# A change to a kernel

A Trainium2 kernel in raw Bass. Each change is traced through the code before it is run; then its result is given, and at the end why.

## The inputs

From the reference program:

~~~python
kernel_name = 'mk_gnn_preln_d1_gnn_r8_4d08a3'
_drawn_inputs = setup_inputs
def setup_inputs(seed: int=0):
    np.random.seed(seed)
    _w = jnp.asarray
    def _rec_inputs():
        import jax
        import jax.numpy as jnp
        _gk = jax.random.key(seed)
        x = -0.000202 + 1 * jax.random.normal(jax.random.fold_in(_gk, 1), (12500, 64), jnp.float32)
        src = jax.random.randint(jax.random.fold_in(_gk, 2), (400000,), 0, 12500, jnp.int32)
        dst = jax.random.randint(jax.random.fold_in(_gk, 3), (400000,), 0, 12500, jnp.int32)
        _o = jnp.argsort(dst, stable=True)
        src = src[_o]
        dst = dst[_o]
        edge_attr_32 = -5.16925e-05 + 1.00005 * jax.random.normal(jax.random.fold_in(_gk, 12), (400000, 32), jnp.float32)
        return (x, src, dst, edge_attr_32)
    x, src, dst, edge_attr_32 = _rec_inputs()
    def _L0_gnn_setup():
        import jax, jax.numpy as jnp
        import numpy as np
        N_NODES = 12500
        N_EDGES = 400000
        EDGE_OUT = 32
        HID = 128
        NODE_OUT = 64
        N_GRAPHS = 16
        key = jax.random.key(seed)
        ks = jax.random.split(key, 9)
        x = jax.random.normal(ks[0], (N_NODES, 64), dtype=jnp.float32)
        edge_index = jax.random.randint(ks[1], (2, N_EDGES), 0, N_NODES, dtype=jnp.int64)
        edge_attr = jax.random.normal(ks[2], (N_EDGES, EDGE_OUT), dtype=jnp.float32)
        u = jax.random.normal(ks[3], (N_GRAPHS, 1), dtype=jnp.float32)
        batch = jnp.sort(jax.random.randint(ks[4], (N_NODES,), 0, N_GRAPHS, dtype=jnp.int64))
        d_in = 3 * EDGE_OUT + 1
        W1 = jax.random.normal(ks[5], (d_in, HID), dtype=jnp.float32) / np.sqrt(d_in)
        b1 = jnp.zeros((HID,), dtype=jnp.float32)
        W2 = jax.random.normal(ks[6], (HID, NODE_OUT), dtype=jnp.float32) / np.sqrt(HID)
        b2 = jnp.zeros((NODE_OUT,), dtype=jnp.float32)
        return {'x': x, 'edge_index': edge_index, 'edge_attr': edge_attr, 'u': u, 'batch': batch, 'W1': W1, 'b1': b1, 'W2': W2, 'b2': b2}
    _L0_gnn_all = _L0_gnn_setup()
    _L0_gnn_in = {k: v for k, v in _L0_gnn_all.items() if k in ('u', 'W1', 'b1', 'W2', 'b2')}
    del _L0_gnn_all
    return {'x': x, 'src': src, 'dst': dst, 'edge_attr_32': edge_attr_32, 'L0_gnn_u': _L0_gnn_in['u'], 'L0_gnn_W1': _L0_gnn_in['W1'], 'L0_gnn_b1': _L0_gnn_in['b1'], 'L0_gnn_W2': _L0_gnn_in['W2'], 'L0_gnn_b2': _L0_gnn_in['b2']}
def setup_inputs(seed=0):
    import zlib
    import numpy as np
    out = dict(_drawn_inputs(seed))
    spreads = {'L0_gnn_b1': (0.0, 0.289), 'L0_gnn_b2': (0.0, 0.1)}
    factors = {'L0_gnn_u': 3.002}
    for name, (base, spread) in spreads.items():
        noise = np.random.default_rng([zlib.crc32(name.encode()), seed]).standard_normal(out[name].shape)
        drawn = base * np.exp(spread * noise) if base else spread * noise
        out[name] = jnp.asarray(drawn.astype(out[name].dtype))
    for name, factor in factors.items():
        out[name] = (out[name] * factor).astype(out[name].dtype)
    return out
~~~

## The kernel

This version passes the check below. Parts that the changes do not touch are left out, as marked.

~~~python
from contextlib import ExitStack
import numpy as np
import concourse.bass as bass
from concourse import mybir
FP32 = mybir.dt.float32
BF16 = mybir.dt.bfloat16
I32 = mybir.dt.int32
ALU = mybir.AluOpType
ACT = mybir.ActivationFunctionType
AXIS_X = mybir.AxisListType.X
FLT_MAX = float(np.finfo(np.float32).max)
SEGMENTS = [(3, 7, 1), (8, 11, 1), (73, 42, 3), (25, 22, 2), (9, 12, 1), (4, 8, 1), (3, 7, 1)]
FOLD_AT = [6, 20, 100]
BLOCKS = 98
PLANE = 128 * BLOCKS
BASE = [1 + sum(s[1] + 1 for s in SEGMENTS[:k]) for k in range(len(SEGMENTS) + 1)]
FILLS = 6
FILL_CHUNKS = 19
PLANES = BASE[1] + FILLS * FILL_CHUNKS
assert BASE[-1] <= PLANES
def build(nc, x, src, edge_attr, u, w1, b1, w2, b2, out, rows):
    P = 128
    EDGES, FEAT = edge_attr.shape
    NODES, NODE_OUT = x.shape
    HID = w1.shape[1]
    assert -(-NODES // P) == BLOCKS
    TILES = EDGES // P
    GROUP = 5
    GROUPS = 5
    CHUNK = GROUP * GROUPS
    SOON = 4 * CHUNK
    CHUNKS = TILES // CHUNK
    assert EDGES == P * CHUNK * CHUNKS
    G_ALL = CHUNKS * GROUPS
    SLOTS = 7
    COLS = SLOTS * FEAT
    ROUNDS = BLOCKS // (2 * SLOTS)
    HALVES = 2 * ROUNDS
    assert ROUNDS * 2 * SLOTS == BLOCKS
    CAT = 3 * FEAT
    FULL_P = NODES // BLOCKS
    REST = NODES - FULL_P * BLOCKS
    BANK_COLS = 512
    RING = 18
    LAG_OUT = 2
    LAG_STORE = 5
    EARLY_END, MIDDLE_END, LATE_END = 3, 11, 20
    EARLY, MIDDLE, REMAIN = [(z - a) * FILLS for a, z in ((1, EARLY_END), (EARLY_END, MIDDLE_END), (MIDDLE_END, LATE_END))]
    SEGS = len(SEGMENTS)
    LAST = SEGS - 1
    first = [sum(s[0] for s in SEGMENTS[:k]) for k in range(SEGS + 1)]
    assert first[SEGS] == CHUNKS
    ranks = [s[1] for s in SEGMENTS]
    parts = [s[2] for s in SEGMENTS]
    depth = [w // k for w, k in zip(ranks, parts)]
    assert all(d * k == w for d, k, w in zip(depth, parts, ranks)) and parts[LAST] == 1
    FOLDED_EARLY = len(FOLD_AT)
    for s in range(FOLDED_EARLY):
        assert FOLD_AT[s] >= first[s + 1] + 2 and FOLD_AT[s] + ROUNDS * parts[s] <= CHUNKS
        assert FOLD_AT[s] <= first[s + 1] + RING - 2
        assert all((c - FOLD_AT[s]) % parts[s] == 0 for c in first if FOLD_AT[s] < c < FOLD_AT[s] + ROUNDS * parts[s])
    assert LATE_END - 1 == FILL_CHUNKS and EARLY_END <= first[1] and MIDDLE_END <= first[2] and LATE_END <= first[3]
    assert BASE[1] + EARLY >= BASE[2] and BASE[1] + EARLY + MIDDLE >= BASE[3]
    DEPTH = max(depth)
    RANKS = max(ranks)
    def levels(n):
        out_levels = []
        while n > 1:
            out_levels.append((n // 2, n - n // 2))
            n -= n // 2
        return out_levels
    pair_base = [ROUNDS * sum(parts[:s]) for s in range(SEGS)]
    PAIRS = ROUNDS * sum(parts)
    last_steps = 1 + len(levels(depth[LAST]))
    pair_steps = [3 + d for d in depth[:LAST]] + [2 * last_steps]
    step_base = [1 + sum(ROUNDS * parts[j] * pair_steps[j] for j in range(s)) for s in range(SEGS + 1)]
    STEPS = step_base[SEGS] - 1
    HALF_LAST = depth[LAST] // 2
# ... lines 79 to 81 left out
    with ctx:
        def sb(name, shape, dt):
            return ctx.enter_context(nc.sbuf_tensor(name, shape, dt))
        def ps(name, shape, dt):
            return ctx.enter_context(nc.psum_tensor(name, shape, dt))
        def sem(name):
            return ctx.enter_context(nc.semaphore(name))
# ... lines 89 to 94 left out
        FILL = PLANE * FEAT // P // 2
        zeros = sb("zeros", [P, FILL], FP32)
        win = sb("win", [P, 2, DEPTH, COLS], FP32)
        raised = sb("raised", [P, 2, DEPTH, COLS], FP32)
        src_i = win[:, 0, :, :].rearrange("p r n -> p (r n)")[:, 0:TILES].bitcast(I32)
        owner = raised[:, 0, :, :].rearrange("p r n -> p (r n)")[:, 0:TILES]
        src_f = sb("src_f", [P, TILES], FP32)
        owner_2 = sb("owner_2", [P, TILES, 2], BF16)
        block_2 = sb("block_2", [P, TILES, 2], BF16)
        run_sum = sb("run_sum", [P, BLOCKS, FEAT], FP32)
        run_max = sb("run_max", [P, BLOCKS, FEAT], FP32)
# ... lines 106 to 110 left out
        earlier = lent[:, 1, :, :]
# ... lines 112 to 140 left out
        hidden = sb("hidden", [HID, SLOTS * P], FP32)
        LATE = 4
        late = sb("late", [P, LATE, SLOTS * NODE_OUT], FP32)
        paired = lent[:, :, :, :].rearrange("p k g m -> p (k g m)").bitcast(FP32)[:, 0:2 * HALF_LAST * COLS]\
            .rearrange("p (h r n) -> p h r n", h=2, r=HALF_LAST)
        start_ps = ps("start_ps", [P, BANK_COLS], FP32)
        hot_t_ps = ps("hot_t_ps", [P, 2 * BANK_COLS], BF16)
        same_ps = ps("same_ps", [P, 2 * BANK_COLS], FP32)
        place_ps = ps("place_ps", [P, 2 * BANK_COLS], FP32)
        peak_ps = ps("peak_ps", [P, BANK_COLS], FP32)
        misc_ps = ps("misc_ps", [P, BANK_COLS], FP32)
        count_ps = place_ps[:, BANK_COLS + P:BANK_COLS + P + BLOCKS]
        peak = peak_ps[:, 0:2 * COLS].rearrange("p (h n) -> p h n", h=2)
        evens = peak_ps[:, 2 * COLS:2 * COLS + P // 2]
        assert 2 * COLS + P // 2 <= BANK_COLS and DEPTH * SLOTS <= 128
        last_masks = [peak_ps[:, h * 128:h * 128 + depth[LAST] * SLOTS] for h in range(2)]
        assert depth[LAST] * SLOTS <= 128
        most_ps = place_ps[0:1, 2 * P:3 * P]
        src_soon = sem("src_soon")
        src_loaded = sem("src_loaded")
        weights_loaded = sem("weights_loaded")
        x_cleared = sem("x_cleared")
        x_loaded = sem("x_loaded")
        const_made = sem("const_made")
        const_cast = sem("const_cast")
        split_done = sem("split_done")
        owner_paired = sem("owner_paired")
        results_cleared = sem("results_cleared")
        first_filled = sem("first_filled")
        early_filled = sem("early_filled")
        middle_filled = sem("middle_filled")
        late_filled = sem("late_filled")
        hot_ready = sem("hot_ready")
        hot_transposed = sem("hot_transposed")
        hot_copied = sem("hot_copied")
        same_ready = sem("same_ready")
        earlier_ready = sem("earlier_ready")
        start_moved = sem("start_moved")
        start_copied = sem("start_copied")
        count_copied = sem("count_copied")
        count_turned = sem("count_turned")
        left_step = sem("left_step")
        place_ready = sem("place_ready")
        picked_sum = sem("picked_sum")
        rank_clamped = sem("rank_clamped")
        position_ready = sem("position_ready")
        edges_loaded = [sem(f"edges_loaded{k}") for k in range(GROUPS)]
        edges_sent = [sem(f"edges_sent{k}") for k in range(GROUPS)]
        group_begun = sem("group_begun")
        win_loaded = [sem(f"win_loaded{h}") for h in range(2)]
        unit_step = sem("unit_step")
        win_raised = sem("win_raised")
        pairs_added = sem("pairs_added")
        unit_summed = sem("unit_summed")
        sum_folded = sem("sum_folded")
# ... lines 196 to 216 left out
        PLACE_BANK = [0, 1, 0, 1, 0]
        PLACE_USER = [1, 3, 2, 2, 2]
        LAG_TRANSPOSE, LAG_SAME, LAG_EARLIER, LAG_PLACE = 1, 2, 3, 4
        BANK_TILES = BANK_COLS // P
        SPANS = [(0, 4), (4, SLOTS)]
        cat_banks = [same_ps[0:CAT, k * BANK_COLS:(k + 1) * BANK_COLS] for k in range(2)]
        hid_banks = [hot_t_ps[:, :].bitcast(FP32), start_ps[:, :]]
        side_sums = [misc_ps[:, h * 256:h * 256 + COLS] for h in range(2)]
        last_sums = [place_ps[:, h * BANK_COLS:h * BANK_COLS + COLS] for h in range(2)]
        X_SPANS = [(0, FULL_P // 16 * 16), (FULL_P // 16 * 16, FULL_P)]
        def blocks_of_rest(f):
            return max(0, min(SLOTS, REST - f * SLOTS))
        out_sems = [[sum(16 * (len(X_SPANS) + (blocks_of_rest(e) > 0)) for e in range(f + 1) if e % LATE == k)
                     for f in range(HALVES)] for k in range(LATE)]
        OUT_SEMS = [out_sems[k][HALVES - 1] for k in range(LATE)]
        def place_slot(j):
            return place_ps[:, PLACE_BANK[j] * BANK_COLS:PLACE_BANK[j] * BANK_COLS + P]
        def has(n, lag):
            return n is None or lag <= n < G_ALL + lag
        def placed_segment(n, s):
            return s if n is None else next(k for k in range(SEGS) if n - LAG_PLACE < first[k + 1] * GROUPS)
        def opens(n):
            return n is not None and n - LAG_PLACE in [c * GROUPS for c in first[0:SEGS]]
        def lands(q, at):
            return q * (16 + 32 * (CHUNKS - 1)) + (at * 32 + 16)
        def sent(q, s):
            return q * (CHUNKS * 16 * GROUP) + first[s + 1] * 16 * GROUP
        def end_register(eng, name):
            end = eng.alloc_register(name)
            eng.reg_mov(end, 1)
            return end
        def end_pass(eng, q, end):
            eng.wait_ge(passes_ready, q + 1)
            eng.sem_inc(pass_seen, 1)
            eng.reg_load(end, passes_i[0:1, 0:1])
            eng.wait_ge(pass_over, q + 1)
            eng.sem_inc(pass_seen, 1)
        def pair_at(s, q, r, j):
            return (s, q * PAIRS + (r * parts[s] + (pair_base[s] + j)), r * 2, j * depth[s],
                    q * STEPS + (r * (parts[s] * pair_steps[s]) + (step_base[s] + j * pair_steps[s])))
# ... lines 257 to 288 left out
        def load_half(eng, s, f, r, h):
            plane = BASE[s] + r
            part = rows[plane * PLANE:(plane + depth[s]) * PLANE, :]
            eng.dma_start(win[:, h, 0:depth[s], :],
                          part.rearrange("(w p b) f -> p w (b f)", p=P, b=BLOCKS)[:, :, bass.ds(f * COLS, COLS)])\
                .then_inc(win_loaded[h], 16)
        def run_folds(eng, q, fold, folds, begin_fold=None):
            for of in folds:
                if begin_fold is not None:
                    begin_fold(of)
                with eng.Fori(0, ROUNDS) as r:
                    for j in range(parts[of]):
                        fold(pair_at(of, q, r, j))
        block = ctx.enter_context(nc.Block())
        @block.sync
        def _(sp):
            end = end_register(sp, "sp_end")
            sp.dma_start(src_i[:, 0:SOON], src_view[:, 0:SOON]).then_inc(src_soon, 16)
            def fill(plane, done):
                sp.dma_start(rows[bass.ds(plane * PLANE, PLANE), :].rearrange("(p k b) f -> p k (b f)", p=P, k=2),
                             zeros[:, :].unsqueeze(1).to_broadcast([P, 2, FILL])).then_inc(done, 16)
            def load_group(c, at, k):
                sp.dma_start(edges[:, k, :], edge_view[:, bass.ds((at * CHUNK + k * GROUP) * FEAT, GROUP * FEAT)])\
                    .then_inc(edges_loaded[k], 16)
            sp.wait_ge(const_made, 1)
            with sp.Fori(0, end) as q:
                def load_x():
                    sp.wait_ge(x_cleared, q + 1)
                    for a, z in X_SPANS:
                        sp.dma_start(x_sb[a:z, :], x[a * BLOCKS:z * BLOCKS, :].rearrange("(p b) n -> p (b n)", b=BLOCKS))\
                            .then_inc(x_loaded, 16)
                    sp.dma_start(x_sb[FULL_P:FULL_P + 1, 0:REST * NODE_OUT],
                                 x[FULL_P * BLOCKS:NODES, :].rearrange("(p b) n -> p (b n)", b=REST)).then_inc(x_loaded, 16)
                def chunk(at, done):
                    c = q * CHUNKS + at
                    for k in range(GROUPS):
                        sp.wait_ge(edges_sent[k], c * (16 * GROUP))
                        load_group(c, at, k)
                        if done is not None:
                            fill(at * FILLS + (BASE[1] - FILLS + k), done)
                            if k == GROUPS - 1:
                                fill(at * FILLS + (BASE[1] - 1), done)
                        sp.wait_ge(position_ready, c * GROUPS + (k + 1))
                        sp.dma_start(position[:, k * GROUP:(k + 1) * GROUP],
                                     ahead[:, at % RING, k * GROUP:(k + 1) * GROUP]).then_inc(edges_loaded[k], 16)
                for r in range(ranks[0]):
                    fill(BASE[0] + r, first_filled)
                for k in range(GROUPS):
                    load_group(q * CHUNKS, 0, k)
                sp.dma_start(src_i[:, SOON:TILES], src_view[:, SOON:TILES]).then_inc(src_loaded, 16)
                for a, z, done in ((1, EARLY_END, early_filled), (EARLY_END, MIDDLE_END, middle_filled),
                                   (MIDDLE_END, LATE_END, late_filled), (LATE_END, first[3], None),
# ... lines 341 to 347 left out
                def load_last(f):
                    p = q * PAIRS + (pair_base[LAST] + f // 2)
                    sp.wait_ge(win_raised, p * 2 + (f % 2 + 1))
                    sp.wait_ge(unit_summed, p * 2 + (f % 2 + 1))
                    load_half(sp, LAST, f, 0, f % 2)
                def store(f):
# ... lines 354 to 361 left out
                    if rest > 0:
                        at = FULL_P * BLOCKS + f * SLOTS
                        sp.dma_start(out[at:at + rest, :].rearrange("(p b) n -> p (b n)", b=rest),
                                     late[FULL_P:FULL_P + 1, k, 0:rest * NODE_OUT]).then_inc(out_written[k], 16)
                for f in range(HALVES + LAG_STORE):
                    if f < HALVES:
# ... lines 368 to 375 left out
        def _(pool):
# ... lines 377 to 386 left out
            for s in range(SEGS):
                nc.gpsimd.memset(shift[:, s, :], float(BASE[s])).then_inc(const_made, 1)
            nc.gpsimd.memset(run_sum[:, :, :], 0.0)
            nc.gpsimd.memset(run_max[:, :, :], -FLT_MAX).then_inc(results_cleared, 1)
# ... lines 391 to 416 left out
        def _(pe):
# ... lines 418 to 421 left out
            with pe.Fori(0, end) as q:
                def transpose_tile(m, slot, j, begin):
                    if j == 0:
                        pe.wait_ge(hot_ready, m + 1)
                        if not begin:
                            pe.wait_ge(hot_copied, m)
                    last = nc.tensor.transpose(hot_t_ps[0:BLOCKS, j * P:(j + 1) * P],
                                               hot_block[:, slot * GROUP + j, :], ident_b[:, :])
                    if j == GROUP - 1:
                        last.then_inc(hot_transposed, 1)
                def match_tile(m, slot, j, begin):
                    if j == 0:
                        pe.wait_ge(hot_copied, m + 1)
                    if j in (0, BANK_TILES) and not begin:
                        pe.wait_ge(earlier_ready, m * 2 - (1 if j == 0 else 0))
                    hot = hot_block_t[:, slot, j * P:(j + 1) * P]
                    if j in (0, BANK_TILES):
# ... lines 439 to 446 left out
                def turn_counts(s):
                    pe.wait_ge(picked_sum, q * TILES + first[s + 1] * CHUNK)
                    nc.tensor.transpose(count_ps, seg_count[:, :], ident_f[0:BLOCKS, 0:BLOCKS])\
                        .then_inc(count_turned, 1)
                def open_segment(s):
                    if s > 0:
                        pe.wait_ge(count_copied, q * SEGS + s)
                    nc.tensor.matmul(start_ps[0:BLOCKS, 0:P], ident_f[0:BLOCKS, 0:BLOCKS], shift[:, s, :],
                                     start=True, stop=False, skip_group_check=True).then_inc(start_moved, 1)
                    if s > 0:
                        turn_counts(s - 1)
# ... lines 458 to 472 left out
                def step(c, at, n, g, s):
                    group = c * GROUPS + g
                    if has(n, LAG_PLACE) and opens(n):
                        open_segment(placed_segment(n, s))
                    fill = []
                    if has(n, LAG_TRANSPOSE):
                        fill += [(transpose_tile, LAG_TRANSPOSE, j) for j in range(GROUP)]
                    if has(n, LAG_SAME):
                        fill += [(match_tile, LAG_SAME, j) for j in range(GROUP)]
                    for j in range(GROUP):
                        if has(n, LAG_PLACE):
                            place_tile(group - LAG_PLACE, (g - LAG_PLACE) % GROUPS, j, n == LAG_PLACE,
                                       placed_segment(n, s) if opens(n) else 0)
                        for work, lag, k in fill[2 * j:2 * j + 2]:
                            work(group - lag, (g - lag) % GROUPS, k, n == lag)
                def sum_ranks(pair, h, a, z):
                    s, p, _, _, _ = pair
                    if a == 0:
                        pe.wait_ge(win_loaded[h], p * 16 + 16)
                        pe.wait_ge(sum_folded, p * 2 + (h + 2))
                    for r in range(a, z):
                        last = nc.tensor.matmul(side_sums[h], ident_f[:, :], win[:, h, r, :], start=(r == 0),
                                                stop=(r == depth[s] - 1))
                    if z == depth[s]:
                        last.then_inc(unit_summed, 1)
                def chunk(c, at, n, s, pair, wrapped):
                    for g in range(GROUPS):
                        step(c, at, None if n is None else n + g, g, s)
                        if pair is not None and g > 0:
                            half = depth[pair[0]] // 2
                            sum_ranks(pair, (g - 1) // 2, *((half, depth[pair[0]]), (0, half))[g % 2])
                def fold(pair):
                    s, p, _, _, _ = pair
                    for h in range(2):
                        pe.wait_ge(win_loaded[h], p * 16 + 16)
                        pe.wait_ge(sum_folded, p * 2 + (h + 1))
                        for r in range(depth[s]):
                            last = nc.tensor.matmul(last_sums[h], ident_f[:, :], win[:, h, r, :], start=(r == 0),
                                                    stop=(r == depth[s] - 1))
                        last.then_inc(unit_summed, 1)
# ... lines 513 to 519 left out
                def warm_up():
                    pe.wait_ge(sum_folded, q * (PAIRS * 2) + (pair_base[LAST] * 2 + 2))
                    pe.wait_ge(edges_sent[GROUPS - 1], q * (CHUNKS * 16 * GROUP) + CHUNKS * 16 * GROUP)
                    for _ in range(5):
                        nc.tensor.matmul(misc_ps[:, :], ident_f[:, :], zeros[:, 0:BANK_COLS], start=True, stop=True)
# ... lines 525 to 529 left out
                def sum_last(f):
                    h = f % 2
                    pe.wait_ge(pairs_added, q * HALVES + (f + 1))
                    pe.wait_ge(sum_folded, q * (PAIRS * 2) + (pair_base[LAST] * 2 + (2 if f < 2 else f + 1)))
                    if f >= 2:
                        pe.wait_ge(sums_added, q * HALVES + (f - 1))
                    for r in range(HALF_LAST):
                        last = nc.tensor.matmul(last_sums[h], ident_f[:, :], paired[:, h, r, :], start=(r == 0),
                                                stop=(r == depth[LAST] - HALF_LAST - 1))
                    for r in range(2 * HALF_LAST, depth[LAST]):
                        last = nc.tensor.matmul(last_sums[h], ident_f[:, :], win[:, h, r, :], start=False, stop=True)
                    last.then_inc(unit_summed, 1)
                def transpose_cat(f):
                    pe.wait_ge(sums_taken, q * HALVES + (f + 1))
                    pe.wait_ge(means_taken, q * HALVES + (f + 1))
                    pe.wait_ge(peaks_taken, q * HALVES + (f + 1))
                    if f > 0:
                        pe.wait_ge(cat_copied, q * (2 * HALVES) + 2 * f)
                    for k, (a, z) in enumerate(SPANS):
                        for b in range(a, z):
                            last = nc.tensor.transpose(cat_banks[k][:, (b - a) * P:(b - a + 1) * P],
                                                       cat[:, f % 2, b, :], ident_f[:, :])
                        last.then_inc(cat_transposed, 1)
                def sum_hidden(f):
                    for k, (a, z) in enumerate(SPANS):
                        pe.wait_ge(cat_copied, q * (2 * HALVES) + (2 * f + k + 1))
                        if f > 0:
                            pe.wait_ge(hidden_ready, q * (2 * HALVES) + (2 * f + k - 1))
                        nc.tensor.matmul(hid_banks[k][:, 0:(z - a) * P], w1_sb[:, :], cat_t[:, a * P:z * P],
                                         start=True, stop=True).then_inc(hidden_summed, 1)
                def sum_out(f):
                    if f > 0:
                        pe.wait_ge(out_added, q * HALVES + f)
                    for k, (a, z) in enumerate(SPANS):
                        pe.wait_ge(hidden_ready, q * (2 * HALVES) + (2 * f + k + 1))
                        for b in range(a, z):
                            last = nc.tensor.matmul(misc_ps[:, b * NODE_OUT:(b + 1) * NODE_OUT],
                                                    hidden[:, b * P:(b + 1) * P], w2_sb[:, :], start=True, stop=True)
                    last.then_inc(out_summed, 1)
# ... lines 569 to 577 left out
        def _(act):
            end = end_register(act, "act_end")
            act.dma_start(w1_sb[:, :], w1[0:CAT, :]).then_inc(weights_loaded, 16)
            act.dma_start(w1_u[:, :], w1[CAT, :].rearrange("(h o) -> h o", o=1)).then_inc(weights_loaded, 16)
            act.dma_start(b1_sb[:, :], b1.rearrange("(h o) -> h o", o=1)).then_inc(weights_loaded, 16)
            act.dma_start(u_sb[:, :], u[0:1, :].to_broadcast([HID, 1])).then_inc(weights_loaded, 16)
            act.dma_start(w2_sb[:, :], w2[:, :]).then_inc(weights_loaded, 16)
            act.dma_start(b2_sb[:, :], b2.rearrange("(o n) -> o n", o=1).to_broadcast([P, NODE_OUT]))\
                .then_inc(weights_loaded, 16)
            def pair_owners(done, a, z):
                act.wait_ge(split_done, done)
                nc.scalar.activation(owner_2[:, a:z, 0], owner[:, a:z], ACT.Copy).then_inc(owner_paired, 1)
                nc.scalar.activation(owner_2[:, a:z, 1], owner[:, a:z], ACT.Copy, bias=-1.0).then_inc(owner_paired, 1)
            pair_owners(3, 0, SOON)
            with act.Fori(0, end) as q:
                def copy_count(value):
                    act.wait_ge(start_moved, value)
                    nc.scalar.activation(seg_count[:, :], start_ps[0:BLOCKS, 0:P], ACT.Copy).then_inc(count_copied, 1)
                def copy_start(m, j, s, opening, begin):
                    if opening and s > 0:
                        copy_count(m * GROUP + (q * SEGS + s))
                    act.wait_ge(start_moved, m * GROUP + (q * SEGS + (s + j + 1)))
                    if not begin:
                        act.wait_ge(place_ready, m * GROUP + (j + 1 - GROUP))
                    nc.scalar.activation(start_sb[:, j, :], start_ps[0:BLOCKS, 0:P], ACT.Copy)\
                        .then_inc(start_copied, 1)
                def mark_earlier(m, slot, part):
                    a, z = ((0, BANK_TILES), (BANK_TILES, GROUP))[part]
                    act.wait_ge(same_ready, m * 2 + (part + 1))
                    nc.scalar.activation(earlier[:, slot, a * P:z * P], same_ps[:, a * P:z * P], ACT.Relu)\
                        .then_inc(earlier_ready, 1)
                def step(c, at, n, g, s):
                    group = c * GROUPS + g
                    slot = (g - LAG_TRANSPOSE) % GROUPS
                    for j in range(GROUP):
                        if has(n, LAG_PLACE):
                            copy_start(group - LAG_PLACE, j, placed_segment(n, s), j == 0 and opens(n), n == LAG_PLACE)
                        if j in (0, 1) and has(n, LAG_EARLIER):
                            mark_earlier(group - LAG_EARLIER, (g - LAG_EARLIER) % GROUPS, j)
                        if j == 3 and has(n, LAG_TRANSPOSE):
                            act.wait_ge(hot_transposed, group - LAG_TRANSPOSE + 1)
                            nc.scalar.activation(hot_block_t[:, slot, 0:2 * P], hot_t_ps[0:BLOCKS, 0:2 * P], ACT.Copy)
                    if has(n, LAG_TRANSPOSE):
                        nc.scalar.activation(hot_block_t[:, slot, 2 * P:], hot_t_ps[0:BLOCKS, 2 * P:GROUP * P], ACT.Copy)\
                            .then_inc(hot_copied, 1)
                def begin_fold(s):
                    for k in range(GROUPS):
                        act.wait_ge(edges_sent[k], sent(q, s))
                def load_pair(pair, h):
                    of, p, f, r, _ = pair
                    act.wait_ge(win_raised, p * 2 + (h + 1))
                    act.wait_ge(unit_summed, p * 2 + (h + 1))
                    load_half(act, of, f + h, r, h)
                def chunk(c, at, n, s, pair, wrapped):
                    for g in range(GROUPS):
                        if pair is not None and g < 2:
                            load_pair(pair, g)
                        step(c, at, None if n is None else n + g, g, s)
                    if n == GROUPS:
                        pair_owners(q * 5 + 8, SOON, TILES)
                def fold(pair):
                    for h in range(2):
                        load_pair(pair, h)
                run_chunks(act, q, chunk, begin_fold)
                for g in range(LAG_PLACE):
                    step(q * CHUNKS + CHUNKS, CHUNKS, G_ALL + g, g, LAST)
                copy_count(q * (TILES + SEGS) + TILES + SEGS)
                run_folds(act, q, fold, range(FOLDED_EARLY, LAST), begin_fold)
                act.wait_ge(mlp_prep, q * 4 + 4)
                def concatenate(f):
                    h = f % 2
                    act.wait_ge(sums_added, q * HALVES + (f + 1))
                    if f >= 2:
                        act.wait_ge(cat_transposed, q * (2 * HALVES) + (2 * f - 2))
                    nc.scalar.activation(cat[:, h, :, 0:FEAT], run_sum[:, f * SLOTS:(f + 1) * SLOTS, :], ACT.Copy)\
                        .then_inc(sums_taken, 1)
                def copy_cat(f):
                    for k, (a, z) in enumerate(SPANS):
                        act.wait_ge(cat_transposed, q * (2 * HALVES) + (2 * f + k + 1))
                        if f > 0:
                            act.wait_ge(hidden_summed, q * (2 * HALVES) + (2 * f + k - 1))
                        nc.scalar.activation(cat_t[:, a * P:z * P], cat_banks[k][:, 0:(z - a) * P], ACT.Copy)\
                            .then_inc(cat_copied, 1)
                def make_hidden(f):
                    if f > 0:
                        act.wait_ge(out_summed, q * HALVES + f)
                    for k, (a, z) in enumerate(SPANS):
                        act.wait_ge(hidden_summed, q * (2 * HALVES) + (2 * f + k + 1))
                        nc.scalar.activation(hidden[:, a * P:z * P], hid_banks[k][:, 0:(z - a) * P],
                                             ACT.Relu, bias=bias1[:, 0:1]).then_inc(hidden_ready, 1)
                for f in range(HALVES):
                    concatenate(f)
                    copy_cat(f)
                    make_hidden(f)
                end_pass(act, q, end)
        @block.vector
        def _(dve):
            end = end_register(dve, "dve_end")
            dve.wait_ge(const_made, 6)
            nc.vector.tensor_scalar(evens, iota_i[:, 0:P // 2], 2.0, None, ALU.mult).then_inc(const_cast, 1)
            nc.vector.tensor_copy(iota_f[:, :], iota_i[:, 0:RANKS]).then_inc(const_cast, 1)
            nc.vector.tensor_copy(later_b[:, :], later_f[:, :]).then_inc(const_cast, 1)
            nc.vector.tensor_copy(ident_b[:, :], ident_f[:, :]).then_inc(const_cast, 1)
            nc.vector.memset(turn[:, :], 1.0)
            nc.vector.memset(shift_all[:, :], 0.0)
            dve.sem_inc(win_raised, 2)
            dve.sem_inc(sum_folded, 2)
            dve.sem_inc(unit_step, 1)
            def split(done, a, z):
                nc.vector.tensor_copy(src_f[:, a:z], src_i[:, a:z]).then_inc(split_done, 1)
                dve.wait_ge(split_done, done + 1)
                nc.vector.tensor_scalar(src_i[:, a:z], src_f[:, a:z], -(BLOCKS - 1) / 2, 1.0 / BLOCKS, ALU.add, ALU.mult)\
                    .then_inc(split_done, 1)
                dve.wait_ge(split_done, done + 2)
                nc.vector.tensor_copy(owner[:, a:z], src_i[:, a:z]).then_inc(split_done, 1)
                dve.wait_ge(split_done, done + 3)
                nc.vector.scalar_tensor_tensor(block_2[:, a:z, 0], owner[:, a:z], -float(BLOCKS), src_f[:, a:z],
                                               ALU.mult, ALU.add).then_inc(split_done, 1)
                dve.wait_ge(split_done, done + 4)
                nc.vector.tensor_scalar(block_2[:, a:z, 1], block_2[:, a:z, 0], -1.0, None, ALU.add).then_inc(split_done, 1)
            dve.wait_ge(src_soon, 16)
            split(0, 0, SOON)
            dve.wait_ge(const_cast, 4)
            dve.wait_ge(split_done, 5)
            dve.wait_ge(owner_paired, 2)
            with dve.Fori(0, end) as q:
                def make_hot(hot, ids, values, at, a, z):
                    pairs = values // 2
                    return nc.vector.tensor_tensor(
                        hot[:, a:z, :].rearrange("p t (v w) -> p t v w", w=2),
                        ids[:, bass.ds(at * CHUNK + a, z - a), :].unsqueeze(2).to_broadcast([P, z - a, pairs, 2]),
                        evens[:, 0:pairs].unsqueeze(1).unsqueeze(3).to_broadcast([P, z - a, pairs, 2]), ALU.is_equal)
                def pick_rank(m, slot, j):
                    t = slot * GROUP + j
                    dve.wait_ge(place_ready, m * GROUP + (j + 1))
                    nc.vector.tensor_tensor_reduce(out=picked[:, j, :], in0=place_slot(j), in1=hot_owner[:, t, :],
                                                   scale=1.0, scalar=0.0, op0=ALU.mult, op1=ALU.add,
                                                   accum_out=rank_f[:, t:t + 1]).then_inc(picked_sum, 1)
                def make_positions(m, slot, c, at, s, direct, wrapped):
                    mine = slice(slot * GROUP, (slot + 1) * GROUP)
                    dve.wait_ge(picked_sum, m * GROUP + GROUP)
                    nc.vector.tensor_scalar(rank_c[:, mine], rank_f[:, mine], float(BASE[s] + ranks[s]),
                                            float(BASE[s] - 1), ALU.min, ALU.max).then_inc(rank_clamped, 1)
                    dve.wait_ge(rank_clamped, m + 1)
                    if wrapped:
                        dve.wait_ge(edges_sent[slot], c * (16 * GROUP) - (RING - 1) * 16 * GROUP)
                    place = position[:, mine] if direct else ahead[:, at % RING, mine]
                    nc.vector.scalar_tensor_tensor(place, rank_c[:, mine], float(PLANE),
                                                   src_f[:, bass.ds(at * CHUNK + slot * GROUP, GROUP)],
                                                   ALU.mult, ALU.add).then_inc(position_ready, 1)
                def take_counts(s):
                    done = q * (3 * SEGS) + 3 * s
                    dve.wait_ge(count_turned, q * SEGS + (s + 1))
                    nc.vector.tensor_scalar(left_t[:, s, :], count_ps, -float(BASE[s]), None, ALU.add).then_inc(left_step, 1)
                    dve.wait_ge(left_step, done + 1)
                    nc.vector.tensor_tensor(left_sum[:, :], left_sum[:, :], left_t[:, s, :], ALU.add)
                    nc.vector.reduce_max(most_s[:, :], left_t[:, s, :], axis=AXIS_X).then_inc(left_step, 1)
                    dve.wait_ge(left_step, done + 2)
                    nc.vector.scalar_tensor_tensor(most_p[:, :], most_s[:, :], -float(ranks[s]), most_p[:, :],
                                                   ALU.add, ALU.max).then_inc(left_step, 1)
                def step(c, at, n, g, s, wrapped):
                    group = c * GROUPS + g
                    mine = placed_segment(n, s)
                    if opens(n) and mine > 0:
                        take_counts(mine - 1)
                    for j in range(GROUP):
                        if has(n, LAG_PLACE):
                            pick_rank(group - LAG_PLACE, (g - LAG_PLACE) % GROUPS, j)
                        if j in (2, 3) and has(n, 0):
                            a, z = g * GROUP, (g + 1) * GROUP
                            if j == 2:
                                make_hot(hot_block, block_2, BLOCKS, at, a, z)
                            else:
                                make_hot(hot_owner, owner_2, P, at, a, z).then_inc(hot_ready, 1)
                    if has(n, LAG_PLACE):
                        make_positions(group - LAG_PLACE, (g - LAG_PLACE) % GROUPS, c - 1 if g < LAG_PLACE else c,
                                       at - 1 if g < LAG_PLACE else at, mine,
                                       n is not None and n < LAG_PLACE + GROUPS, wrapped)
                def raise_half(s, h, col, r, steps):
                    mask = peak_ps[:, h * 128:h * 128 + depth[s] * SLOTS].rearrange("p (r b) -> p r b", b=SLOTS)
# ... lines 758 to 763 left out
                    nc.vector.scalar_tensor_tensor(
                        raised[:, h, 0:depth[s], :].rearrange("p r (b f) -> p r b f", f=FEAT),
                        mask.unsqueeze(3).to_broadcast([P, depth[s], SLOTS, FEAT]), -FLT_MAX,
                        win[:, h, 0:depth[s], :].rearrange("p r (b f) -> p r b f", f=FEAT), ALU.mult, ALU.add)\
                        .then_inc(win_raised, 1)
                def take_ranks(s, steps, a, z):
                    if a == 0:
                        nc.vector.tensor_copy(peak, raised[:, :, 0, :]).then_inc(unit_step, 1)
                    for r in range(max(a, 1), z):
                        dve.wait_ge(unit_step, steps + (r + 2))
                        nc.vector.tensor_tensor(peak, raised[:, :, r, :], peak, ALU.max).then_inc(unit_step, 1)
                def keep_peak(s, col, steps):
                    dve.wait_ge(unit_step, steps + (depth[s] + 2))
                    mine = run_max[:, bass.ds(col, 2 * SLOTS), :]
                    nc.vector.tensor_tensor(mine, mine, peak_ps[:, 0:2 * COLS].rearrange("p (b f) -> p b f", f=FEAT),
                                            ALU.max).then_inc(unit_step, 1)
                def take_max(f, steps):
# ... lines 781 to 789 left out
                    nc.vector.tensor_tensor(mine, mine, raised[:, h, 0, :].rearrange("p (b f) -> p b f", f=FEAT), ALU.max)\
                        .then_inc(half_peaked, 1)
                    dve.sem_inc(sum_folded, 1)
                def scaled(values, factors, f):
                    return values, factors[:, f * SLOTS:(f + 1) * SLOTS].unsqueeze(2).to_broadcast([P, SLOTS, FEAT])
                def concatenate(f):
                    h, col = f % 2, f * SLOTS
                    sums = run_sum[:, col:col + SLOTS, :]
                    dve.wait_ge(unit_summed, q * (PAIRS * 2) + (pair_base[LAST] * 2 + f + 3))
                    nc.vector.tensor_tensor(sums, sums, last_sums[h].rearrange("p (b f) -> p b f", f=FEAT), ALU.add)\
                        .then_inc(sums_added, 1)
                    dve.wait_ge(half_peaked, q * HALVES + (f + 1))
                    if f >= 2:
                        dve.wait_ge(cat_transposed, q * (2 * HALVES) + (2 * f - 2))
                    nc.vector.tensor_tensor(cat[:, h, :, FEAT:2 * FEAT],
                                            *scaled(run_max[:, col:col + SLOTS, :], nonempty, f),
                                            ALU.mult).then_inc(peaks_taken, 1)
                    dve.wait_ge(sums_added, q * HALVES + (f + 1))
                    nc.vector.tensor_tensor(cat[:, h, :, 2 * FEAT:CAT], *scaled(sums, per_count, f), ALU.mult)\
                        .then_inc(means_taken, 1)
                def fold_sum(p, h, col, sums):
                    dve.wait_ge(unit_summed, p * 2 + (h + 3))
                    mine = run_sum[:, bass.ds(col, SLOTS), :]
                    return nc.vector.tensor_tensor(mine, mine, sums.rearrange("p (b f) -> p b f", f=FEAT), ALU.add)
                def raise_pair(pair, h):
                    of, p, f, r, steps = pair
                    dve.wait_ge(win_loaded[h], p * 16 + 16)
                    raise_half(of, h, f * SLOTS + h * SLOTS, r, steps)
                def max_ranks(pair, a, z):
                    of, p, f, _, steps = pair
                    if a == 0:
                        dve.wait_ge(win_raised, p * 2 + 4)
                    take_ranks(of, steps, a, z)
                    if z == depth[of]:
                        keep_peak(of, f * SLOTS, steps)
                def add_sums(pair, h, sums):
                    _, p, f, _, _ = pair
                    fold_sum(p, h, f * SLOTS + h * SLOTS, sums).then_inc(sum_folded, 1)
                def chunk(c, at, n, s, pair, wrapped):
                    if n == first[1] * GROUPS:
                        dve.wait_ge(results_cleared, 1)
                        dve.wait_ge(split_done, q * 5 + 10)
                        dve.wait_ge(owner_paired, q * 2 + 4)
                    if n == GROUPS:
                        nc.vector.memset(x_sb[P - 32:P, :], 0.0).then_inc(x_cleared, 1)
                    for g in range(GROUPS):
                        if pair is not None and g == 3:
                            add_sums(pair, 0, side_sums[0])
                        step(c, at, None if n is None else n + g, g, s, wrapped)
                        if pair is None:
                            continue
                        half = depth[pair[0]] // 2
                        if g in (1, 2):
                            raise_pair(pair, g - 1)
                        if g == 3:
                            max_ranks(pair, 0, half)
                        if g == 4:
                            max_ranks(pair, half, depth[pair[0]])
                            add_sums(pair, 1, side_sums[1])
                    if n == GROUPS:
                        dve.wait_ge(src_loaded, q * 16 + 16)
                        split(q * 5 + 5, SOON, TILES)
                def fold(pair):
                    for h in range(2):
                        raise_pair(pair, h)
                    max_ranks(pair, 0, depth[pair[0]])
                    for h in range(2):
                        add_sums(pair, h, last_sums[h])
                nc.vector.memset(left_sum[:, :], 0.0)
                nc.vector.memset(most_p[:, :], -1.0)
                run_chunks(dve, q, chunk)
                for g in range(LAG_PLACE):
                    step(q * CHUNKS + CHUNKS, CHUNKS, G_ALL + g, g, LAST, True)
                take_counts(LAST)
                prep = q * 4
                dve.wait_ge(weights_loaded, 6 * 16)
                nc.vector.tensor_scalar(left_sum[:, :], left_sum[:, :], shift_all[:, 0:1], None, ALU.add)\
                    .then_inc(mlp_prep, 1)
                nc.vector.scalar_tensor_tensor(bias1[:, :], w1_u[:, :], u_sb[:, 0:1], b1_sb[:, :], ALU.mult, ALU.add)
                dve.wait_ge(mlp_prep, prep + 1)
                nc.vector.tensor_scalar(divisor[:, :], left_sum[:, :], 1.0, None, ALU.max).then_inc(mlp_prep, 1)
                nc.vector.tensor_scalar(nonempty[:, :], left_sum[:, :], 0.0, None, ALU.is_gt).then_inc(mlp_prep, 1)
                dve.wait_ge(mlp_prep, prep + 3)
                nc.vector.reciprocal(per_count[:, :], divisor[:, :]).then_inc(mlp_prep, 1)
                dve.wait_ge(most_turned, q + 1)
                nc.vector.reduce_max(most[:, :], most_ps, axis=AXIS_X).then_inc(turn_step, 1)
                dve.wait_ge(turn_step, q * 2 + 1)
                nc.vector.scalar_tensor_tensor(passes_i[:, :], most[:, :], 0.0, turn[:, :], ALU.is_gt, ALU.add)\
                    .then_inc(passes_ready, 1)
                nc.vector.tensor_scalar(turn[:, :], turn[:, :], 1.0, None, ALU.add).then_inc(turn_step, 1)
                for s in range(SEGS):
                    nc.vector.tensor_scalar(shift[:, s, :], shift[:, s, :], -float(ranks[s]), None, ALU.add)
                nc.vector.tensor_scalar(shift_all[:, :], shift_all[:, :], float(sum(ranks)), None, ALU.add)
                run_folds(dve, q, fold, [FOLDED_EARLY])
                dve.wait_ge(x_loaded, q * (16 * (len(X_SPANS) + 1)) + 16 * (len(X_SPANS) + 1))
                dve.wait_ge(sum_folded, q * (PAIRS * 2) + (pair_base[FOLDED_EARLY + 1] * 2 + 2))
                nc.vector.tensor_copy(peak_ps[:, 0:NODE_OUT], b2_sb[:, :]).then_inc(bias_moved, 1)
                dve.wait_ge(bias_moved, q * 2 + 1)
                x_blocks = x_sb[:, :].rearrange("p (b n) -> p b n", n=NODE_OUT)
                nc.vector.tensor_tensor(x_blocks, x_blocks,
                                        peak_ps[:, 0:NODE_OUT].unsqueeze(1).to_broadcast([P, BLOCKS, NODE_OUT]), ALU.add)\
                    .then_inc(x_biased, 1)
                dve.wait_ge(x_biased, q + 1)
                dve.sem_inc(bias_moved, 1)
                run_folds(dve, q, fold, range(FOLDED_EARLY + 1, LAST))
                def add_out(f):
                    dve.wait_ge(out_summed, q * HALVES + (f + 1))
                    k = f % LATE
                    if f >= LATE:
                        dve.wait_ge(out_written[k], q * OUT_SEMS[k] + out_sems[k][f - LATE])
                    cols = slice(f * SLOTS * NODE_OUT, (f + 1) * SLOTS * NODE_OUT)
                    nc.vector.tensor_tensor(late[:, k, :], x_sb[:, cols], misc_ps[:, 0:SLOTS * NODE_OUT], ALU.add)\
                        .then_inc(out_added, 1)
                def raise_last(f):
# ... lines 904 to 908 left out
                    nc.vector.tensor_tensor(paired[:, h, :, :], win[:, h, 0:HALF_LAST, :],
                                            win[:, h, HALF_LAST:2 * HALF_LAST, :], ALU.add).then_inc(pairs_added, 1)
                    mask = last_masks[h].rearrange("p (r b) -> p r b", b=SLOTS)
                    if f == 0:
# ... lines 913 to 918 left out
                    nc.vector.scalar_tensor_tensor(
                        raised[:, h, 0:depth[LAST], :].rearrange("p r (b f) -> p r b f", f=FEAT),
                        mask.unsqueeze(3).to_broadcast([P, depth[LAST], SLOTS, FEAT]), -FLT_MAX,
                        win[:, h, 0:depth[LAST], :].rearrange("p r (b f) -> p r b f", f=FEAT), ALU.mult, ALU.add)\
                        .then_inc(win_raised, 1)
                for f in range(HALVES + LAG_OUT):
# ... lines 925 to 938 left out
def kernel(x, src, dst, edge_attr_32, L0_gnn_u, L0_gnn_W1, L0_gnn_b1, L0_gnn_W2, L0_gnn_b2):
# ... lines 940 to 945 left out
    for name, value in given.items():
        a = np.ascontiguousarray(value)
        arrays[f"in_{name}"] = a
        aps[name] = nc.dram_tensor(f"in_{name}", a.shape, mybir.dt.from_np(a.dtype), kind="ExternalInput").ap()
    edges, feat = aps["edge_attr"].shape
    out = nc.dram_tensor("out", aps["x"].shape, FP32, kind="ExternalOutput").ap()
    rows = nc.dram_tensor("sorted_rows", (PLANES * PLANE, feat), FP32, kind="Internal").ap()
# ... lines 953 to 956 left out
~~~

## The check

Each version is built for the chip and then run in the instruction-level simulator with its race detector on. The run must end, and the outputs must be finite and agree with the reference within bounds. A version can fail by a data race, a semaphore race, a deadlock, NaN or inf, wrong values, a read of memory that it has not written, or a refusal by the build. The simulator fills memory that was never written with NaN and refuses most reads of bytes that still belong to an earlier tile.

## Change 1, to the kernel above

~~~diff
--- before.py
+++ after.py
@@ -29,6 +29,10 @@
     GROUPS = 5
     CHUNK = GROUP * GROUPS
     SOON = 4 * CHUNK
+    LARGE = float(2 ** 23)
+    PIECE = 512
+    PIECES = [(a, min(a + PIECE, TILES)) for a in range(SOON, TILES, PIECE)]
+    assert NODES < LARGE and len(PIECES) >= GROUPS
     CHUNKS = TILES // CHUNK
     assert EDGES == P * CHUNK * CHUNKS
     G_ALL = CHUNKS * GROUPS
@@ -165,6 +169,11 @@
         const_cast = sem("const_cast")
         split_done = sem("split_done")
         owner_paired = sem("owner_paired")
+        ids_cast = sem("ids_cast")
+        ids_split = sem("ids_split")
+        piece_ready = sem("piece_ready")
+        block_made = sem("block_made")
+        block_paired = sem("block_paired")
         results_cleared = sem("results_cleared")
         first_filled = sem("first_filled")
         early_filled = sem("early_filled")
@@ -628,13 +637,49 @@
                     act.wait_ge(win_raised, p * 2 + (h + 1))
                     act.wait_ge(unit_summed, p * 2 + (h + 1))
                     load_half(act, of, f + h, r, h)
+                def cast_ids(g):
+                    rest = slice(SOON, TILES)
+                    if g == 0:
+                        act.wait_ge(src_loaded, q * 16 + 16)
+                        nc.scalar.activation(src_f[:, rest], src_i[:, rest], ACT.Copy).then_inc(ids_cast, 1)
+                    if g == 1:
+                        act.wait_ge(ids_cast, q * 3 + 1)
+                        nc.scalar.activation(owner[:, rest], src_f[:, rest], ACT.Copy,
+                                             bias=-(BLOCKS - 1) / 2 / BLOCKS, scale=1.0 / BLOCKS).then_inc(ids_cast, 1)
+                    if g == 2:
+                        act.wait_ge(ids_cast, q * 3 + 2)
+                        nc.scalar.activation(owner[:, rest], owner[:, rest], ACT.Copy, bias=LARGE).then_inc(ids_cast, 1)
+                    if g == 3:
+                        act.wait_ge(ids_cast, q * 3 + 3)
+                        nc.scalar.activation(owner_2[:, rest, 0], owner[:, rest], ACT.Copy, bias=-LARGE)\
+                            .then_inc(owner_paired, 1)
+                    if g == 4:
+                        nc.scalar.activation(owner_2[:, rest, 1], owner[:, rest], ACT.Copy, bias=-LARGE - 1.0)\
+                            .then_inc(owner_paired, 1)
+                def pair_block(i):
+                    a, z = PIECES[i]
+                    act.wait_ge(block_made, q * len(PIECES) + (i + 1))
+                    nc.scalar.activation(block_2[:, a:z, 1], block_2[:, a:z, 0], ACT.Copy, bias=-1.0)\
+                        .then_inc(block_paired, 1)
+                def lend_piece(i):
+                    a, z = PIECES[i]
+                    if i > 0:
+                        pair_block(i - 1)
+                    nc.scalar.activation(misc_ps[:, 0:z - a], owner[:, a:z], ACT.Copy, bias=-LARGE)\
+                        .then_inc(piece_ready, 1)
                 def chunk(c, at, n, s, pair, wrapped):
                     for g in range(GROUPS):
                         if pair is not None and g < 2:
                             load_pair(pair, g)
+                        if isinstance(at, int) and at == 2:
+                            cast_ids(g)
+                        if isinstance(at, int) and at == 3:
+                            lend_piece(g)
                         step(c, at, None if n is None else n + g, g, s)
-                    if n == GROUPS:
-                        pair_owners(q * 5 + 8, SOON, TILES)
+                    if isinstance(at, int) and at == 3:
+                        for i in range(GROUPS, len(PIECES)):
+                            lend_piece(i)
+                        pair_block(len(PIECES) - 1)
                 def fold(pair):
                     for h in range(2):
                         load_pair(pair, h)
@@ -701,6 +746,11 @@
             dve.wait_ge(split_done, 5)
             dve.wait_ge(owner_paired, 2)
             with dve.Fori(0, end) as q:
+                def subtract_owner(i):
+                    a, z = PIECES[i]
+                    dve.wait_ge(piece_ready, q * len(PIECES) + (i + 1))
+                    nc.vector.scalar_tensor_tensor(block_2[:, a:z, 0], misc_ps[:, 0:z - a], -float(BLOCKS), src_f[:, a:z],
+                                                   ALU.mult, ALU.add).then_inc(block_made, 1)
                 def make_hot(hot, ids, values, at, a, z):
                     pairs = values // 2
                     return nc.vector.tensor_tensor(
@@ -828,14 +878,15 @@
                 def chunk(c, at, n, s, pair, wrapped):
                     if n == first[1] * GROUPS:
                         dve.wait_ge(results_cleared, 1)
-                        dve.wait_ge(split_done, q * 5 + 10)
-                        dve.wait_ge(owner_paired, q * 2 + 4)
                     if n == GROUPS:
                         nc.vector.memset(x_sb[P - 32:P, :], 0.0).then_inc(x_cleared, 1)
                     for g in range(GROUPS):
                         if pair is not None and g == 3:
                             add_sums(pair, 0, side_sums[0])
                         step(c, at, None if n is None else n + g, g, s, wrapped)
+                        if isinstance(at, int) and at == 3:
+                            for i in range(g, g + 1 if g < GROUPS - 1 else len(PIECES)):
+                                subtract_owner(i)
                         if pair is None:
                             continue
                         half = depth[pair[0]] // 2
@@ -846,9 +897,10 @@
                         if g == 4:
                             max_ranks(pair, half, depth[pair[0]])
                             add_sums(pair, 1, side_sums[1])
-                    if n == GROUPS:
-                        dve.wait_ge(src_loaded, q * 16 + 16)
-                        split(q * 5 + 5, SOON, TILES)
+                    if isinstance(at, int) and at == 3:
+                        dve.wait_ge(owner_paired, q * 2 + 4)
+                        dve.wait_ge(block_paired, q * len(PIECES) + len(PIECES))
+                        dve.sem_inc(ids_split, 1)
                 def fold(pair):
                     for h in range(2):
                         raise_pair(pair, h)
~~~

### Trace

1. The diff, hunk by hunk:
 - Constants: `LARGE` = 2^23, `PIECE` = 512, `PIECES` over tiles 100..3125.
 - Five new semaphores: `ids_cast`, `ids_split`, `piece_ready`, `block_made`, `block_paired`.
 - ScalarE: `cast_ids` (reads `src_i`; writes `src_f`, `owner`, `owner_2`), `lend_piece` (writes `misc_ps`) and `pair_block` (writes `block_2[...,1]`), in chunks 2 and 3. The old `pair_owners(q * 5 + 8, SOON, TILES)` goes.
 - VectorE: `subtract_owner` reads `misc_ps` and `src_f`, writes `block_2[...,0]`. The late `split` and its waits on `src_loaded`, `split_done` and `owner_paired` go; waits on `owner_paired` and `block_paired` come at the end of chunk 3.

2. Sizes. TILES = 400000/128 = 3125, CHUNK = 25, SOON = 100. The pieces start at 100, 612, 1124, 1636, 2148 and 2660, so there are 6, the last 465 long. The assert `len(PIECES) >= GROUPS` holds (6 ≥ 5). A piece of 512 fp32 is 2048 bytes, exactly the `misc_ps` bank. NODES 12500 < 2^23.

3. Do the new blocks run? `run_chunks` is left out, so whether `at` is a Python int for chunks 2 and 3 is not visible. The old code tested `n == first[1] * GROUPS` = 15, and `opens(n)` needs a known n where a segment opens, so chunk 3 has a known n. Chunk 2 is not proved by a printed line; no verdict rests on it being otherwise.

4. Ordering on ScalarE. `cast_ids(0)` waits `src_loaded >= q*16+16`, then casts. g = 1 waits `ids_cast >= q*3+1`, g = 2 waits +2, g = 3 waits +3. There are three increments a pass, so q*3 is right. g = 4 reads the same `owner`, behind the g = 3 wait. `owner` is in `raised[:, 0]`: 14*224 = 3136 columns cover 3125. `src_i` is in `win[:, 0]` and its last reader is the g = 0 cast, finished by the g = 1 wait. The first fold is at chunk 6, where ScalarE itself issues the `win` load.

5. Can a piece be overwritten in `misc_ps`? `lend_piece(i)` first calls `pair_block(i - 1)`, which waits `block_made >= q*6 + i`, the completion of the VectorE read of piece i-1. VectorE waits `piece_ready >= q*6 + i + 1`. The two alternate, so neither a bank collision nor an overwrite arises between them. TensorE's `side_sums` use this bank only with a pair, from chunk 6 on, and VectorE's wait on `piece_ready` 6 precedes that fold. `sum_out` and `warm_up` belong to the end of a pass, on the far side of the pass handshake.

6. Can chunk 3 deadlock? At g = 1 ScalarE waits for `block_made` 1. VectorE produces it after its step g = 0, which needs `place_ready`, which needs `start_copied` from ScalarE's step g = 0, already issued. VectorE at g = 4 wants pieces 4 and 5: piece 4 is lent before ScalarE's step 4, and piece 5 after it, behind `block_made` 5. Then `pair_block(5)` gives `block_paired` 6, and VectorE waits exactly q*6+6. No cycle shows.

7. The removed waits. The old chunk-3 opening waited `split_done` and `owner_paired`. Chunk 3's `make_hot` reads tiles 75..99, prepared before the loop. Chunk 4 reads from tile 100, after the new end-of-chunk waits. `block_paired` 6 implies every `block_made`, and `owner_paired` q*2+4 covers both columns of `owner_2`. VectorE first reads the `src_f` tail as an operand behind `piece_ready`, issued after the waits on `ids_cast`. The `raised` write at the first fold follows both. `ids_split` has no printed waiter, so its increment holds nothing back.

8. Is the arithmetic equal to the old? Old: `(src_f - 48.5) / 98`, converted to int, gives floor(s/98). New: x = s/98 - 48.5/98, then `owner + LARGE`, then `- LARGE`. The second step relies on fp32 rounding to an integer at 2^23. For a node id s = 98 (owner 1): x = 49.5/98 = 0.5051; 8388608.505 lies where fp32 spacing is 1, so it becomes 8388609, owner 1. For s = 12499: x = 12450.5/98 = 127.046, giving 8388735, owner 127. The nearest approach to a half is 0.5/98 = 0.0051, far above the error of the first fp32 step.

9. What of s < 49, where x is negative? The sum falls below 2^23, into [2^22, 2^23), where fp32 spacing is 0.5, not 1. For s = 0: x = -0.4949, sum 8388607.5051, rounded to 8388607.5. After `bias=-LARGE`, `owner_2[...,0]` = -0.5. With `bias=-LARGE - 1.0` = -8388609 (exact in fp32), column 1 is -1.5. Both survive bf16. For s = 23: x = -0.2602, nearest multiple of 0.5 is -0.5 again. For s = 30: x = -0.1888 gives 0, right. So ids 0..23 get owner -0.5; s = 24 is near the tie at -0.25.

10. Does anything downstream mend the half? `subtract_owner` computes -0.5 * -98 + s = s + 49: a wrong block, 49..72. `make_hot` compares with `evens` 0, 2, 4, ... by `is_equal`; neither -0.5 nor -1.5 matches, so the `hot_owner` row is all zero. `pick_rank` multiplies by that row and sums, so the rank is 0. `make_positions` clamps with `min`, then `max(BASE[s] - 1)`, which selects plane BASE[s]-1, the spare plane in front of the segment (BASE adds s[1]+1 per segment). Each fold loads from `plane = BASE[s] + r`, never that plane. The edge is dropped.

11. Could the count or the extra passes recover it? The counts come from the same hot vectors (`start_ps`, turned to `count_ps`); the place matmul is partly left out, but a zero owner row leaves no owner to count under. The `most` test would see no leftover, and any later pass would recompute the same -0.5.

12. Size of the damage. Tiles 0..99 still use `split`; the other 3025 of 3125 (96.8%) use the new path. Nodes 0..23 have about 32 edges each and keep about one. Their sum, max and mean are then nearly empty, and W1 and W2 carry that into all 64 outputs of those rows. Values stay finite, since an empty maximum is multiplied by `nonempty`. That is 24 rows of 12500, but with errors as large as the outputs, not rounding noise.

13. Operand legality. ScalarE reading int32 SBUF, writing fp32 to PSUM and taking immediate scale and bias is in line with the Trainium skill's PSUM page (4-byte writes to PSUM are allowed). `subtract_owner` has one PSUM tensor input and one SBUF input, which is allowed as well.

14. Weighing. Handshakes, waits and spaces close on printed lines, apart from the unseen chunk unrolling. The rounding constant fails with certainty on every schedule for ids 0..23: 2^23 plus a negative value has half-integer spacing. The forecast is finite but wrong values; the remaining doubt is whether the bounds tolerate 24 bad rows.

Verdict before the run: it gives wrong values (chance of passing: 8 in 100).

### Result

The version failed with a data race.

~~~text
RaceCondition: Single-core race (core 0)
WRITE(sorted_rows) without proper synchronization with prior op WRITE(sorted_rows) that updates edges_sent3 to 464, but this WRITE only waited on edges_sent3 >= 400. Both are SDMA packets (numbered per (queue, engine) ring, over the whole run, in the order their producers registered them): prior is packet #143 on SWDGE queue 0 (qPoolDynamic) engine 3; current is packet #145 on SWDGE queue 0 (qPoolDynamic) engine 0: different SDMA engines of one queue, and nothing but a waited semaphore orders packets across engines. Remedy: wait the earlier DMA's semaphore before issuing the later one, or keep [cut]
Prior Instruction I-1223 :  PL DMACopy out=[dt.float32@sorted_rows_set:[[32, 1542912], [1, 32]]] in=[dt.float32@edges_set+576:[[800, 128], [1, 32]], dt.int32@position_set+18:[[25, 128], [1, 1]], R[Pool_last_index_1221]] queue=qPoolDynamic mode=Copy oob_is_err=True cce_op=AluOpType.bypass single_packet=False ant_dge_precooked=False  update:S[edges_sent3]+=16
Current Instruction I-1234 :  PL DMACopy out=[dt.float32@sorted_rows_set:[[32, 1542912], [1, 32]]] in=[dt.float32@edges_set+640:[[800, 128], [1, 32]], dt.int32@position_set+20:[[25, 128], [1, 1]], R[Pool_last_index_1232]] queue=qPoolDynamic mode=Copy oob_is_err=True cce_op=AluOpType.bypass single_packet=False ant_dge_precooked=False  update:S[edges_sent4]+=16
~~~

## Trying a fix

Steps 9 and 10 found this fault. Prior slot 18 (`edges_sent3` 464 = 5*80 + 64) and current slot 20 are tiles 143 and 145, past SOON; unplaced edges sharing an id hit one `sorted_rows` row in plane BASE[1] - 1. `LARGE` needs unit spacing on both sides.

~~~diff
--- before.py
+++ after.py
@@ -30,5 +30,5 @@
     CHUNK = GROUP * GROUPS
     SOON = 4 * CHUNK
-    LARGE = float(2 ** 23)
+    LARGE = float(3 * 2 ** 22)
     PIECE = 512
     PIECES = [(a, min(a + PIECE, TILES)) for a in range(SOON, TILES, PIECE)]
~~~

With `LARGE` = 12582912, every sum from -0.4949 to 127.05 above it stays between 2^23 and 2^24, where fp32 spacing is 1. Ids 0 to 97 then give owner 0, and `-LARGE - 1.0` remains exact. Edges of low ids regain separate ranks and rows. No wait, count or space changes. The remaining risk is a later fault that the race stopped the run from reaching, such as one at the first fold in chunk 6. Chance of passing: 88 in 100.

The patched version passed the check.

The run confirms that whole owners remove the race and give outputs within the bounds; the patched version was not run on a chip. The patch cures the fault at its source, adds no wait, and gives up no overlap or part of the change. "Steps 9 and 10 found this fault" holds for the owner and the discard plane; the shared row was not in them. The message names no row; that the two writes meet in plane BASE[1] - 1 is worked out from the printed clamp.

## Why change 1 failed

Here, the writes by different scatter DMAs need a waited semaphore between them unless their bytes differ; the message and the Trainium skill's page "DMA: Bandwidth & Descriptors" both support this. Before the change, distinct ranks kept rows of one id apart wherever the clamp left them distinct. `load_half` does not read the discard row, so the race alone spoils nothing read, but on a chip (not run) the same owners would drop edges and give wrong results.

The trace in hindsight. Step 10 stopped at "The edge is dropped", and step 12 counted the dropped edges only as lost data. No step asked whether two discard writes share a row. The printed arithmetic answers that: with the rank clamped to one constant per segment, `rank_c * PLANE + src_f` depends, within a segment, only on the id.

Step 12 counted about 32 edges for each of these nodes, which makes repeats within a segment all but certain. `edges_sent` has one semaphore per group, and a group's five increments of 16 do not order it against its neighbours. The Pool lines that issue the scatters are left out; the message shows that the later one waited only for 400, which is five whole chunks and does not count the earlier scatter's 464. The race detector met such a pair before any output was compared, so the wrong values forecast in step 14 did not get to show.

Step 14's "Handshakes, waits and spaces close on printed lines" was too wide, because no step had checked the order of the scatters into `sorted_rows`, whose rows the change alters. The arithmetic of steps 8 and 9 recounts correctly.

To carry over. When a change can alter indices that feed scatters left unordered because their rows are distinct, follow each wrong index to its row and ask whether two writes now meet there, even in a discard row. For rounding by adding a large constant, check the fp32 spacing on the negative side too.
